# A change to a kernel

A Trainium2 kernel in raw Bass. Each change is traced through the code before it is run; then its result is given, and at the end why.

## The inputs

From the reference program:

~~~python
kernel_name = 'mk_conv_seq_d2_conv_nhwc64_r4_99efa2'
~~~

The reference program's inputs, by name, type and shape:

~~~text
x: float32 [4, 64, 64, 16]
L0_conv_g1: float32 [16]
L0_conv_b1: float32 [16]
L0_conv_g2: float32 [16]
L0_conv_b2: float32 [16]
L0_conv_w_te: float32 [16, 32]
L0_conv_b_te: float32 [32]
L0_conv_w_fc: float32 [64, 64]
L0_conv_b_fc: float32 [64]
L0_conv_w_tp: float32 [32, 16]
L0_conv_b_tp: float32 [16]
L0_conv_w_fe: float32 [16, 32]
L0_conv_b_fe: float32 [32]
L0_conv_w_dw: float32 [3, 3, 1, 32]
L0_conv_b_dw: float32 [32]
L0_conv_w_fp: float32 [32, 16]
L0_conv_b_fp: float32 [16]
L1_conv_w_hidden: float32 [16, 192]
L1_conv_w_qkv: float32 [3, 3, 192, 192]
L1_conv_w_out: float32 [64, 16]
L1_conv_ln1_scale: float32 [16]
L1_conv_ln1_bias: float32 [16]
L1_conv_ln2_scale: float32 [64]
L1_conv_ln2_bias: float32 [64]
~~~

## The kernel

This version passes the check below. Parts that the changes do not touch are left out, as marked.

~~~python
from contextlib import ExitStack
# ... lines 2 to 8 stand in the diff
P = 128
NB, S, C = 4, 64, 16
G2 = NB // 2
H0 = 32
U = S // 2 + 1
S2 = S + 2
HID = 192
CH = HID // 3
# ... lines 17 to 25 stand in the diff
NX = 4
NW = S // NX
WJ = NX + 2
KW = WJ * C + WJ
WARM = 7
FPN = 96
def columns(*sizes):
    at, place = 0, {}
    for name, n in sizes:
        place[name] = (at, at + n)
        at += n
    return place, at
FIRST, NFIRST = columns(("f1c", 2 * U), ("f1s", 2 * U), ("mask", 2 * NB), ("sign", 1))
MORE, NMORE = columns(("dre", S), ("dim", S), ("selre", S), ("selim", S), ("nselim", S), ("ev", 2 * S), ("e2", P), ("ident", P),
# ... lines 40 to 46 stand in the diff
def constants():
    first, more, taps = np.zeros((P, NFIRST)), np.zeros((P, NMORE)), np.zeros((C, NTAPC))
    def put(name, a):
# ... lines 50 to 54 left out
    th = 2 * np.pi * np.outer(n, np.arange(U)) / S
    eye2 = np.eye(2)
    put("f1c", np.einsum("ab,yu->aybu", eye2, np.cos(th)).reshape(P, 2 * U))
# ... lines 58 to 90 left out
    pr, pc = np.meshgrid(np.arange(8), np.arange(8), indexing="ij")
# ... lines 92 to 114 left out
def laid_out(i):
    w = np.zeros((P, NWTS), np.float32)
    def put(name, a, row=0, at=0):
# ... lines 118 to 144 left out
    for q in range(2):
        put("hid", i["L1_conv_w_hidden"][:, 96 * q:96 * q + 96].T, at=H0 * q)
    wq = i["L1_conv_w_qkv"].transpose(2, 1, 0, 3).reshape(2, HID // 2, TAPS * HID).transpose(1, 0, 2)
    norm2 = np.concatenate([np.broadcast_to(i["L1_conv_" + v], (P, CH)) for v in ("ln2_scale", "ln2_bias")], 1)
    return w, np.ascontiguousarray(wq), np.ascontiguousarray(norm2)
def two_blocks(nc, x, weights, wqkv, first, more, taps, ones_rows, norm2, out):
    with ExitStack() as ctx:
        def sb(name, shape, dtype=F32):
            return ctx.enter_context(nc.sbuf_tensor(name, shape, dtype))
        def sem(name):
            return ctx.enter_context(nc.semaphore(name))
# ... lines 156 to 162 stand in the diff
                if name in place:
                    lo, hi = place[name]
                    return k[0:min(rows, k.shape[0]), lo:hi]
        def vec(name, rows=P):
            n = WTS["vecs"][0] + VECS.index(name)
            return wt[0:rows, n:n + 1]
        xt = sb("xt", [P, G2, S, C])
        x1 = sb("x1", [P, G2, S, C])
        x2 = sb("x2", [P, G2, S, C])
        xc = sb("xc", [P, G2, S, C])
        sq = sb("sq", [P, G2, S, C])
        zp = sb("zp", [P, G2, S2, C])
        st = sb("st", [P, G2, 4, S])
        spec = sb("spec", [P, 2 * UV])
        f1 = spec[:, 0:UV].rearrange("p (u b c) -> p u b c", u=U, b=NB)
        hc = spec[:, UV:2 * UV]
        tr = sb("tr", [P, G2, 2, 10, S2])
        UW = S * S2
        arena = sb("arena", [P, 4 * UW])
        sp = arena[:, 0:UV]
        gl = arena[:, 2176:2176 + 4096].rearrange("p (i b n) -> p i b n", i=2, b=NB)
        ht = arena[:, 6272:6272 + 4096].rearrange("p (u n) -> p u n", u=S)
        yy = arena[:, 10368:10368 + 2048].rearrange("p (j q x) -> p j q x", j=4, q=8)
# ... lines 186 to 193 stand in the diff
        wmix2 = sb("wmix2", [P, 2 * C])
        feg = sb("feg", [C, H0])
        brep = sb("brep", [C, KW])
# ... lines 197 to 229 stand in the diff
        f1_mm, f1_dve, f1_act, f2_mm, f2_ev = map(sem, "f1_mm f1_dve f1_act f2_mm f2_ev".split())
        m1_half, m1_mm, gelu1, m2_mm, m2_ev, ht_mm, ht_ev = map(sem, "m1_half m1_mm gelu1 m2_mm m2_ev ht_mm ht_ev".split())
        i1_mm, i1_dve, i1_act, i2_mm, x1_done = map(sem, "i1_mm i1_dve i1_act i2_mm x1_done".split())
        xb_done, zp_zero, x1b_done, uw_zero = map(sem, "xb_done zp_zero x1b_done uw_zero".split())
        w_mm, w_act, w_dve = sem("w_mm"), sem("w_act"), sem("w_dve")
# ... lines 235 to 248 stand in the diff
        def planes(g):
            return sq[:, g].rearrange("p x c -> p (x c)").rearrange("p (c x) -> p c x", c=C)
        def f1_bank(j):
            return bank[(0, 1, 2, 3, 4, 0, 1, 2)[j]]
        def f1_evac(copy, j):
            g, c4 = divmod(j, 4)
            src = f1_bank(j)[:, 0:4 * 2 * U].rearrange("p (c b u) -> p c b u", c=4, b=2)
            return copy(f1[:, :, 2 * g:2 * g + 2, 4 * c4:4 * c4 + 4].rearrange("p u b c -> p c b u"), src)
        def mix_bank(n, turn):
            return bank[(4, 5, 6, 7, 0, 1)[(NB * n + turn) % 6]]
        def w_evac(copy, j):
            g, t4 = divmod(j, 4)
            src = bank[t4][0:WJ * C, :].rearrange("p (t b y) -> p t b y", t=4, b=2)
            return copy(uw[0:WJ * C, 4 * t4:4 * t4 + 4, 2 * g:2 * g + 2, 1:S + 1], src)
        def xs(h):
# ... lines 264 to 277 stand in the diff
            j, r = divmod(n, 4)
            w, b2 = divmod(j, 2)
            return w // 2, w % 2, b2, r // 2, r % 2
        def chunk_landed(engine, n):
# ... lines 282 to 293 stand in the diff
            return w // 2, slice(x0, x0 + 16)
        def unit_after(i):
            return 2 * (i // 4) + i % 4 - 2 if i >= 0 and i % 4 >= 2 else None
# ... lines 297 to 303 stand in the diff
        @block.sync
        def _(sp_):
            xin = x.rearrange("(g b) y x c -> g (b y) x c", g=G2)
            sp_.dma_start(xt[:, 0], xin[0]).then_inc(ld_x0, 16)
            sp_.dma_start(xt[:, 1], xin[1]).then_inc(ld_x1, 16)
            sp_.dma_start(km[:, :], more).then_inc(ld_more, 16)
            sp_.dma_start(wq[:, :, :, :].rearrange("p q t n -> p q (t n)"), wqkv).then_inc(ld_q, 16)
            sp_.dma_start(ln2[:, :, :].rearrange("p i c -> p (i c)"), norm2).then_inc(ld_n2, 16)
            sp_.wait_ge(wfold_ready, 1)
            for t in range(FULL):
                j, e = divmod(t, 2)
# ... lines 315 to 323 stand in the diff
                sp_.wait_ge(tr_ev, 2 * (g + 1))
# ... lines 325 to 336 stand in the diff
                sp_.wait_ge(st_dma[b // 2], 16 * PAD_STORES)
                slots = padded.rearrange("s c b n -> (s c) b n")
                for dy, (row, n) in enumerate(GROUPS):
                    dst = ui[row:row + n, 1 - b % 2].rearrange("p x t y -> p x (t y)")[:, :, at:at + w]
# ... lines 341 to 367 stand in the diff
                    sp_.wait_ge(tiled9, 8 * th + 4 * b2 + 4)
                    load_chunk(1, th, b2)
            ov = out.rearrange("(g b) y x c -> g (b y) x c", g=G2)
            for u in range(8):
                g, cols = unit_cols(u)
                sp_.wait_ge(out_add, u + 1)
                sp_.dma_start(ov[g, :, cols, :], ot[:, g, cols, :]).then_inc(out_st, 16)
            sp_.wait_ge(out_st, 16 * 8)
        @block.gpsimd
        def _(pool):
            pool.memset(eps[:, 0:1], EPS0).then_inc(ready0, 1)
            pool.memset(eps[:, 1:2], EPS1).then_inc(ready0, 1)
            pool.memset(ht[:, U:U + 8, :], 0.0).then_inc(ready0, 1)
            pool.memset(zp[:, :, 0:S2:S2 - 1, :], 0.0).then_inc(zp_zero, 1)
            pool.wait_ge(ld_first, 16)
# ... lines 383 to 389 stand in the diff
            def pool_link(ins_):
# ... lines 391 to 403 stand in the diff
                    pool.tensor_tensor(xt[:, g, xs(h)], xt[:, g, xs(h)], per_channel("b_tp"), ALU.add).then_inc(xb_done, 1)
            pool.wait_ge(m2_mm, 5)
            pool.memset(uw[0:WJ * C, :, :, 0:S2:S2 - 1], 0.0).then_inc(uw_zero, 1)
            for g in range(G2):
                for h in range(2):
                    pool.wait_ge(centred, half_no(1, g, h))
                    pool.tensor_tensor(x1[:, g, xs(h)], x1[:, g, xs(h)], per_channel("b_fp"), ALU.add).then_inc(x1b_done, 1)
            def along(i):
                return ln2[:, i:i + 1, :].broadcast_to([P, 8, CH])
            pool.wait_ge(ld_n2, 16)
            for i in range(15):
# ... lines 415 to 418 left out
                pool.tensor_tensor(y, y, v_of(i), ALU.mult).then_inc(gated, 1)
        @block.scalar
        def _(act):
# ... lines 422 to 428 left out
            def square(k, g, halves=(0, 1)):
                for h in halves:
                    act.wait_ge(centred, half_no(k, g, h))
                    act.activation(sq[:, g, xs(h)], xc[:, g, xs(h)], ACT.Square).then_inc(squared, 1)
            def deviation(k, g, halves=(0, 1)):
                for h in halves:
# ... lines 435 to 450 stand in the diff
            deviation(0, 0)
            square(0, 1)
            deviation(0, 1)
            for j in (1, 3):
                act.wait_ge(f1_mm, j + 1)
                f1_evac(act.copy, j).then_inc(f1_act, 1)
            act.wait_ge(ld_w, 16)
            act.wait_ge(ld_taps, 16)
            act.activation(feg[:, :], const("fe", C), ACT.Copy, scale=vec("g2", C)).then_inc(fe_ready, 1)
            act.activation(brep[:, :], const("onessel", C), ACT.Copy, scale=vec("b2", C)).then_inc(fe_ready, 1)
            act.wait_ge(ld_first, 16)
            act.activation(wmix2[:, :], const("tp"), ACT.Copy, scale=const("sign")).then_inc(mix_ready, 1)
            act.wait_ge(smix_done, 1)
            act.wait_ge(te_mm, 1)
            for b in range(NB):
                for s in range(2):
                    act.activation(wmix1[:, b, s, :], bank[7][:, 0:2 * H0], ACT.Copy,
                                   scale=smix[:, NB * s + b:NB * s + b + 1]).then_inc(mix_ready, 1)
            act.activation(hb[:, 0:1], bank[7][0:H0, 64:65], ACT.Identity, bias=vec("b_te", H0)).then_inc(act_chain, 1)
            act.wait_ge(act_chain, 1)
            act.activation(hb[:, 1:2], hb[:, 0:1], ACT.Copy, scale=float(S * S)).then_inc(mix_ready, 1)
            for j in (5, 7):
# ... lines 473 to 479 stand in the diff
                w = spans(n).stop - spans(n).start
                for turn, b in enumerate(QUADS):
                    act.wait_ge(m1_mm, NB * n + turn + 1)
                    if n >= 2:
                        act.wait_ge(m2_mm, n - 1)
                    act.activation(gl[:, n % 2, b, 0:w], mix_bank(n, turn)[:, 0:w], ACT.Gelu, bias=vec("b_fc")).then_inc(gelu1, 1)
            load_table(ACT.Sqrt)
            for j in (1, 2, 3):
                act.wait_ge(i1_mm, j + 1)
                act.copy(yy[:, j].rearrange("p q x -> p (q x)"), bank[j][:, :]).then_inc(i1_act, 1)
            square(1, 0)
            deviation(1, 0)
            for j in range(4):
# ... lines 493 to 495 left out
                w_evac(act.copy, j).then_inc(w_act, 1)
            for g in range(G2):
                load_table(ACT.Gelu)
                for j in range(4 * g, 4 * g + 4):
                    if j == 2:
                        load_table(ACT.Sqrt)
# ... lines 502 to 522 stand in the diff
                    for j in (4, 5):
# ... lines 524 to 542 stand in the diff
                    act.activation(stat[:, i % 2, 2, :], stat[:, i % 2, 1, :], ACT.Sqrt, bias=eps[:, 1:2], scale=1.0 / CH).then_inc(o_sd, 1)
                i = (n - 8) // 2
                if n % 2 == 0 and 0 <= i < 16:
# ... lines 546 to 564 stand in the diff
                    if i >= 1:
                        act.wait_ge(o_var, i)
                    act.activation(oq, oc[:, i % 3], ACT.Square).then_inc(o_squared, 1)
                u = unit_after((n - 9) // 2)
                if n % 2 == 1 and u is not None:
# ... lines 570 to 572 left out
                    act.copy(fin[:, 0].rearrange("p (x s y) -> p x s y", x=8, s=4),
                             bank[7][:, 0:256].rearrange("p (s x y) -> p x s y", s=4, x=8)).then_inc(pj_ev, 1)
        @block.vector
        def _(dve):
            done = [0]
            def link(ins_):
                ins_.then_inc(chain, 1)
                done[0] += 1
                dve.wait_ge(chain, done[0])
            def bc(a):
                return a.rearrange("p (x a) -> p x a", a=1).broadcast_to([P, S // 2, C])
            def centre(g, h, src):
                link(dve.tensor_reduce(out=st[:, g, 0, xs(h)], in_=src[:, g, xs(h)], axis=AX.X, op=ALU.add))
                dve.scalar_tensor_tensor(out=xc[:, g, xs(h)], in0=bc(st[:, g, 0, xs(h)]), scalar=-1.0 / C, in1=src[:, g, xs(h)],
                                         op0=ALU.mult, op1=ALU.add).then_inc(centred, 1)
            def variance(k, g):
                for h in range(2):
                    dve.wait_ge(squared, half_no(k, g, h))
                    dve.tensor_reduce(out=st[:, g, 1, xs(h)], in_=sq[:, g, xs(h)], axis=AX.X, op=ALU.add).then_inc(var_sum, 1)
            def normalise(k, g, dst):
                for h in range(2):
# ... lines 594 to 612 stand in the diff
            variance(0, 0)
            dve.wait_ge(ld_x1, 16)
            centre(1, 0, xt)
            normalise(0, 0, planes(0).rearrange("p c x -> p x c"))
            centre(1, 1, xt)
            variance(0, 1)
            normalise(0, 1, planes(1).rearrange("p c x -> p x c"))
# ... lines 620 to 636 left out
            dve.wait_ge(dw_w_mm, 1)
            dve.tensor_tensor(wdw[:, :, :, :].rearrange("p a b h -> p (a b) h"), const("dw", KW).rearrange("p (a h) -> p a h", h=H0),
                              bank[6][0:KW, 0:H0].rearrange("p (a h) -> p a h", a=1).broadcast_to([KW, 3 * NX, H0]), ALU.mult).then_inc(wdw_ready, 1)
            for g in range(G2):
                dve.wait_ge(xb_done, 2 * g + 2)
                for xh in range(2):
                    j = 2 * g + xh
                    cols = slice(32 * xh, 32 * xh + 32)
                    dve.wait_ge(i2_mm, j + 1)
                    o = dve.tensor_tensor(x1[:, g, cols, :], x1_bank(j)[:, :].rearrange("p (c x) -> p x c", c=C),
                                          xt[:, g, cols, :], ALU.add)
                    o.then_inc(x1_done, 1)
                    dve.wait_ge(x1_done, j + 1)
                    centre(g, xh, x1)
                if g == 0:
# ... lines 652 to 658 stand in the diff
                    tx = lambda a: a[:, g, 16 * t4:16 * t4 + 16, :].rearrange("p (t x) c -> p t (x c)", t=4)
                    if t4 == 0:
                        dve.wait_ge(x1b_done, 2 * g + 1)
# ... lines 662 to 664 left out
                    dve.tensor_tensor(tx(x2), bank[j][:, 0:4 * FPN].rearrange("p (t n) -> p t n", t=4)[:, :, 0:NX * C],
                                      tx(x1), ALU.add).then_inc(x2_done, 1)
# ... lines 667 to 698 stand in the diff
                    dve.wait_ge(o_sd, i + 1)
                    link(dve.reciprocal(s[:, 3, :], s[:, 2, :]))
                    o = dve.tensor_tensor(y, y, per_group(s[:, 3, :]), ALU.mult)
                    o.then_inc(o_norm, 1)
                    if i == 15:
                        dve.wait_ge(o_norm, 16)
                        for j, op in ((0, ALU.mult), (1, ALU.add)):
                            link(dve.tensor_tensor(y, y, ln2[:, j:j + 1, :].broadcast_to([P, 8, CH]), op))
                        dve.tensor_tensor(y, y, v_of(i), ALU.mult).then_inc(gated_last, 1)
                m = n - 1
                if 0 <= m < 32:
# ... lines 710 to 716 stand in the diff
                    dve.wait_ge(o_squared, i + 1)
                    dve.tensor_reduce(out=stat[:, i % 2, 1, :], in_=groups(oq), axis=AX.X, op=ALU.add).then_inc(o_var, 1)
                i = (n - 3) // 2
                if n % 2 == 1 and 0 <= i < 16:
# ... lines 721 to 723 left out
                    link(dve.tensor_reduce(out=stat[:, i % 2, 0, :], in_=groups(o_bank(i)), axis=AX.X, op=ALU.add))
                    dve.scalar_tensor_tensor(out=groups(oc[:, i % 3]), in0=per_group(stat[:, i % 2, 0, :]), scalar=-1.0 / CH, in1=groups(o_bank(i)),
                                             op0=ALU.mult, op1=ALU.add).then_inc(o_centred, 1)
                u = unit_after((n - 10) // 2)
                if n % 2 == 0 and u is not None:
                    g, cols = unit_cols(u)
                    res = lambda a: a[:, g, cols, :].rearrange("p (h x) c -> p x h c", h=2)
                    dve.wait_ge(pj_ev, u + 1)
                    link(dve.transpose(fin[:, 1], fin[:, 0]))
                    dve.tensor_tensor(res(ot), fin[:, 1].rearrange("p (x h c) -> p x h c", x=8, h=2), res(x2), ALU.add).then_inc(out_add, 1)
        @block.tensor
        def _(pe):
            mm = pe.matmul
            def keep_warm(times, a, free=6, cols=512):
                for _ in range(times):
                    mm(bank[free][:, 0:cols], a[:, 0:P], a[:, 0:cols], start=True, stop=True)
            pe.wait_ge(ready0, 3)
# ... lines 741 to 745 left out
            mm(bank[7][0:H0, 64:65], const("te", C), vec("b1", C), start=True, stop=True).then_inc(te_mm, 1)
# ... lines 747 to 752 left out
            def conv_weights():
# ... lines 754 to 759 left out
                for q in range(2):
                    last = mm(bank[5][0:32, 0:HID], hid[:, q, :], wq[:, q, FULL, :], start=(q == 0), stop=(q == 1))
                last.then_inc(wc_mm, 1)
            pe.wait_ge(ld_first, 16)
            for j in range(8):
# ... lines 765 to 774 left out
                for c in range(4):
                    for r, name in enumerate(("f1c", "f1s")):
                        last = mm(f1_bank(j)[64 * r:64 * r + 64, 2 * U * c:2 * U * (c + 1)], planes(g)[:, 4 * c4 + c, :], const(name),
# ... lines 778 to 782 left out
            for n in range(5):
                for u in range(8 * n, min(8 * n + 8, U)):
                    for r, name in enumerate(("dre", "dim")):
                        last = mm(bank[n][64 * r:64 * r + 64, S * (u % 8):S * (u % 8) + S],
                                  f1[:, u].rearrange("p b c -> p (b c)"), const(name), start=True, stop=True)
                last.then_inc(f2_mm, 1)
            def ht_step(m):
# ... lines 790 to 792 left out
                for u in range(8 * m, min(8 * m + 8, U)):
                    for r, name in enumerate(("selre", "selim") if u < U - 1 else ("nselim", "selre")):
                        last = mm(bank[3][64 * r:64 * r + 64, S * (u % 8):S * (u % 8) + S],
                                  hc[:, S * u:S * u + S], const(name), start=True, stop=True)
                last.then_inc(ht_mm, 1)
            def mix2(n):
# ... lines 799 to 802 left out
                for b in range(NB):
                    last = mm(bank[2][H0 * b:H0 * b + H0, 0:w], wmix2[:, :], gl[:, n % 2, b, 0:w], start=True, stop=True)
# ... lines 805 to 808 left out
            def mix1(n, again):
                w = spans(n).stop - spans(n).start
                for turn, b in enumerate(QUADS):
                    r = turn // 2 if not again else 1 - turn // 2
                    rows = slice(64 * r + 32 * (b // 2), 64 * r + 32 * (b // 2) + 32)
# ... lines 814 to 816 left out
                    last = mm(mix_bank(n, turn)[:, 0:w], wmix1[rows, b].rearrange("p s n -> p (s n)"), sp[rows, spans(n)],
# ... lines 818 to 823 left out
            for turn in range(NB):
                last = mm(mix_bank(0, turn)[:, 0:1], const("fc2", H0), hb[:, 1:2], start=True, stop=True)
# ... lines 826 to 841 left out
            def inverse_x(g):
                for j in range(2 * g, 2 * g + 2):
                    for c in range(8):
                        for b2 in range(2):
                            col = C * (2 * g + b2) + 8 * (j % 2) + c
                            for part in range(2):
                                at = 64 * b2 + 32 * part
                                last = mm(bank[j][at:at + 32, S * c:S * c + S], ht[:, part:part + 32, col],
                                          const("ev")[:, S * part:S * part + S], start=True, stop=True)
                    last.then_inc(i1_mm, 1)
            def inverse_y(g):
# ... lines 853 to 856 left out
                for j in range(2 * g, 2 * g + 2):
                    cols = slice(32 * (j % 2), 32 * (j % 2) + 32)
                    src = yy[:, 2 * g:2 * g + 2, :, cols].rearrange("p j q x -> p (j q) x")
# ... lines 860 to 865 left out
            def windows(g):
                pe.wait_ge(z_done, half_no(1, g, 1))
                for t4 in range(4):
                    if g == 1:
                        pe.wait_ge(x2_done, t4 + 1)
                    for t in range(4):
                        x0 = NX * (4 * t4 + t)
                        last = pe.transpose(bank[t4][0:WJ * C, P * t:P * t + P], zp[:, g, x0:x0 + WJ, :].rearrange("p x c -> p (x c)"),
                                            const("ident"))
                    last.then_inc(w_mm, 1)
            def depthwise(j):
# ... lines 877 to 887 left out
                for dy in range(3):
                    last = mm(bank[4 + t4][:, :], wdw[:, dy].rearrange("p x h -> p (x h)"), uw[0:KW, 4 * t4:4 * t4 + 4, 2 * g:2 * g + 2, dy:dy + S],
                              start=(dy == 0), stop=(dy == 2))
                last.then_inc(dw_mm, 1)
            def project(j):
                g, t4 = divmod(j, 4)
                pe.wait_ge(gelu2, j + 1)
                if j in (2, 3):
                    pe.wait_ge(x1_done, j + 1)
                for t in range(4):
# ... lines 898 to 910 stand in the diff
            pe.wait_ge(ld_ones, 16)
            depthwise(0)
# ... lines 913 to 917 left out
            for j in range(1, 4):
                project(j)
# ... lines 920 to 981 stand in the diff
                    w, p = divmod(u, 2)
                    pe.wait_ge(yt_ev, (n - 8) // 2 + 1)
                    if u >= 1:
                        pe.wait_ge(pj_ev, u)
                    for b2 in range(2):
                        for e in range(2):
                            q = 2 * b2 + e
                            last = mm(bank[7][32 * q:32 * q + 32, 0:256], const("wo"), yt[:, 2 * b2 + p, e, :], start=True, stop=True)
                    last.then_inc(pj_mm, 1)
# ... lines 991 to 1007 left out
~~~

## The check

Each version is built for the chip and then run in the instruction-level simulator with its race detector on. The run must end, and the outputs must be finite and agree with the reference within bounds. A version can fail by a data race, a semaphore race, a deadlock, NaN or inf, wrong values, a read of memory that it has not written, or a refusal by the build. The simulator fills memory that was never written with NaN and refuses most reads of bytes that still belong to an earlier tile.

## Change 1, to the kernel above

~~~diff
--- before.py
+++ after.py
@@ -2,7 +2,7 @@
 import numpy as np
 import concourse.bass as bass
 from concourse import mybir
-F32, BF16 = mybir.dt.float32, mybir.dt.bfloat16
+F32 = mybir.dt.float32
 ACT = mybir.ActivationFunctionType
 ALU = mybir.AluOpType
 AX = mybir.AxisListType
@@ -17,9 +17,8 @@
 SL, NC = 32, 30
 TAPS = 9
 SLOTS = 8 + 2
-PAD_STORES, PART_STORES, CHUNK_LOADS = 3, 6, 2 * 3
+PAD_STORES, CHUNK_LOADS = 3, 3 + 4
 FULL = P // C
-LANES = ((2, 9, 1, 1), (9, 10, 0, 2))
 GROUPS = ((0, 3 * C), (3 * C, 3 * C), (6 * C, 2 * C))
 UV = U * S
 EPS0, EPS1 = 1e-3, 1e-6
@@ -40,7 +39,6 @@
                       ("fq", P), ("fk", P), ("inv4", CH))
 TAPC, NTAPC = columns(("rep", KW), ("onessel", KW), ("one1", KW))
 QUADS = (0, 2, 1, 3)
-SPLIT = [(d, w) for w in range(3) for d in range(3) if (d, w) != (2, 2)]
 VECS = "b_te b1 g1 b_fc g2 b2 b_dw ln1_scale ln1_bias".split()
 WTS, NWTS = columns(("teT", NB * C), ("te", H0), ("fc", 4 * H0), ("fc2", 4 * H0), ("vecs", len(VECS)), ("tp", 2 * C), ("fe", H0),
                     ("bfe", H0), ("dw", 3 * NX * H0), ("wfp", FPN), ("wo", 2 * C), ("b_tp", C), ("b_fp", C), ("hid", 2 * H0))
@@ -156,7 +154,6 @@
         psum = ctx.enter_context(nc.psum_tensor("psum", [P, 8 * 512], F32))
         bank = [psum[:, 512 * i:512 * i + 512] for i in range(8)]
         padded = nc.dram_tensor("padded", (SLOTS, C, NB, 8 * S2), F32, kind="Internal").ap()
-        parts = nc.dram_tensor("parts", (NB, 8, 3, C, 8 * S2), BF16, kind="Internal").ap()
         kf, km, kt, wt = sb("kf", [P, NFIRST]), sb("km", [P, NMORE]), sb("kt", [C, NTAPC]), sb("wt", [P, NWTS])
         def const(name, rows=P):
             for place, k in ((FIRST, kf), (MORE, km), (TAPC, kt), (WTS, wt)):
@@ -186,8 +183,7 @@
         uw = arena[:, 0:NW * NB * S2].rearrange("p (t b y) -> p t b y", t=NW, b=NB)
         gd = arena[:, 4224:4224 + NW * NB * S].rearrange("p (t b y) -> p t b y", t=NW, b=NB)
         ui = arena[:, :].rearrange("p (i z n) -> p i z n", i=2, z=2)[:, :, 0, :].rearrange("p i (x t y) -> p i x t y", x=8, t=8)
-        ui9 = arena[:, 3 * UW:4 * UW].bitcast(BF16).rearrange("p (i x t y) -> p i x t y", i=2, x=8, t=8)
-        ui9_pairs = arena[:, 3 * UW:4 * UW].rearrange("p (i x t y) -> p i x t y", i=2, x=8, t=8)
+        ui9 = arena[:, :].rearrange("p (i z n) -> p i z n", i=2, z=2)[:, :, 1, :].rearrange("p i (x t y) -> p i x t y", x=8, t=8)
         smix = sb("smix", [P, 2 * NB])
         wmix1 = sb("wmix1", [P, NB, 2, 2 * H0])
         hb = sb("hb", [H0, 2])
@@ -197,33 +193,28 @@
         wdw = sb("wdw", [KW, 3, NX, H0])
         wq = sb("wq", [HID // 2, 2, TAPS, HID])
         wfold = x2[:, 0, :, :].rearrange("p x c -> p (x c)")[:, 0:2 * HID]
-        w9 = sb("w9", [C, 2, HID])
-        w9s = sb("w9s", [C, 3, HID], BF16)
         wc = sb("wc", [P, HID])
-        wc9 = sb("wc9", [P, HID], BF16)
-        tr9 = sb("tr9", [P, 2, 3, 10, S2], BF16)
+        wc9 = sb("wc9", [P, HID])
         eps = sb("eps", [P, 2 + 10])
         tile = sb("tile", [P, 2, 4, P])
-        tile9 = sb("tile9", [P, 2, 4, P // 2])
-        tile9_bf = tile9[:, :, :, :].rearrange("p i t n -> p (i t n)").bitcast(BF16).rearrange("p (i t n) -> p i t n", i=2, t=4)
+        tile9 = sb("tile9", [P, 2, P])
         ln2 = sb("ln2", [P, 2, CH])
         stat = sb("stat", [P, 2, 4, 8])
         flat = lambda a: a[:, :, :, :].rearrange("p g x c -> p (g x c)")
-        spare = arena[:, UW:2 * UW]
-        kh = spare[:, 0:1024].rearrange("p (i q n) -> p i q n", i=2, q=2)
-        pr = spare[:, 1024:2048].rearrange("p (i q n) -> p i q n", i=2, q=2)
-        yt = spare[:, 2048:4096].rearrange("p (i e n) -> p i e n", i=4, e=2)
+        kh = spec[:, 16 * HID:16 * HID + 1024].rearrange("p (i q n) -> p i q n", i=2, q=2)
+        pr = [flat(a)[:, 8 * HID:8 * HID + 512].rearrange("p (q n) -> p q n", q=2) for a in (x1, sq)]
+        yt = sb("yt", [P, 4, 2, 256])
         oc = flat(zp)[:, 0:3 * 512].rearrange("p (i n) -> p i n", i=3)
         oq = flat(zp)[:, 3 * 512:4 * 512]
         qkv = [a.rearrange("p (e t n) -> p e t n", e=2, t=4) for a in
                (spec[:, 0:8 * HID], spec[:, 8 * HID:16 * HID], flat(sq)[:, 0:8 * HID], flat(x1)[:, 0:8 * HID])]
-        fin = flat(sq)[:, 8 * HID:8 * HID + 512].rearrange("p (i n) -> p i n", i=2)
+        fin = sb("fin", [P, 2, 256])
         ot = xt
         ld_x0, ld_x1, ld_first, ld_more, ld_taps, ld_w, ld_q, ld_ones = map(
             sem, "ld_x0 ld_x1 ld_first ld_more ld_taps ld_w ld_q ld_ones".split())
-        ready0, zero9, tr_zero = sem("ready0"), sem("zero9"), sem("tr_zero")
-        smix_done, te_mm, dw_w_mm, wc_mm, wfold_ready, w9_ready, w9_split, wc_ld = map(
-            sem, "smix_done te_mm dw_w_mm wc_mm wfold_ready w9_ready w9_split wc_ld".split())
+        ready0, tr_zero, u9_zero = sem("ready0"), sem("tr_zero"), sem("u9_zero")
+        smix_done, te_mm, dw_w_mm, wc_mm, wfold_ready, w9_ready, wc_ld = map(
+            sem, "smix_done te_mm dw_w_mm wc_mm wfold_ready w9_ready wc_ld".split())
         fe_ready, mix_ready, wdw_ready, wo_ready = map(sem, "fe_ready mix_ready wdw_ready wo_ready".split())
         chain, act_chain, pool_chain = sem("chain"), sem("act_chain"), sem("pool_chain")
         centred, squared, var_sum, sd_done, z_done = map(sem, "centred squared var_sum sd_done z_done".split())
@@ -235,14 +226,12 @@
         dw_mm, gelu2, fp_mm, x2_done = sem("dw_mm"), sem("gelu2"), sem("fp_mm"), sem("x2_done")
         tr_mm, tr_ev = sem("tr_mm"), sem("tr_ev")
         st_dma = [sem(f"st_dma{g}") for g in range(G2)]
-        st9_dma = [sem(f"st9_dma{b}") for b in range(NB)]
-        part_act, part_dve = sem("part_act"), sem("part_dve")
         im_ld = [[sem(f"im_ld{b2}{th}") for th in range(2)] for b2 in range(2)]
         tiled, qkv_mm, qkv_ev = sem("tiled"), sem("qkv_mm"), sem("qkv_ev")
         f_mm, k_ev, prod, o_mm = sem("f_mm"), sem("k_ev"), sem("prod"), sem("o_mm")
         o_centred, o_squared, o_var, o_sd, o_norm, gated = map(sem, "o_centred o_squared o_var o_sd o_norm gated".split())
         yt_mm, yt_ev, pj_mm, pj_ev, out_add, out_st = map(sem, "yt_mm yt_ev pj_mm pj_ev out_add out_st".split())
-        ld_n2, gated_last, tiled9 = sem("ld_n2"), sem("gated_last"), sem("tiled9")
+        ld_n2, gated_last, tiled9, tap9_mm = sem("ld_n2"), sem("gated_last"), sem("tiled9"), sem("tap9_mm")
         block = ctx.enter_context(nc.Block())
         def spans(n):
             return slice(512 * n, min(512 * n + 512, UV))
@@ -264,14 +253,8 @@
             return slice(S // 2 * h, S // 2 * (h + 1))
         def half_no(k, g, h):
             return 2 * (G2 * k + g) + h + 1
-        def parts_ready(b):
-            return b + 3 + 2 * (b // 2)
-        def part_of(i, b2):
-            return tr9[:, b2, i, 1:9, 1:S + 1]
-        def left_of(g, b2):
-            return xc[:, g].rearrange("p x c -> p (x c)").rearrange("p (b t y) -> p b t y", b=2, t=8)[:, b2]
         def tr_bank(g, i):
-            return bank[(0, 6)[g] + i]
+            return bank[i] if g == 0 else bank[7]
         def x1_bank(j):
             return bank[(4, 5, 2, 3)[j]]
         def where(n):
@@ -282,12 +265,9 @@
             g, th, b2, _, _ = where(n)
             if n % 4 == 0:
                 engine.wait_ge(im_ld[b2][th], 16 * CHUNK_LOADS * (g + 1))
-        def gather_into(copy, dst, src, e, n):
+        def chunk_at(n):
             g, th, b2, p, yh = where(n)
-            for h in range(2):
-                a = src[:, 1 - b2, :, 4 * th + 2 * p + h, 4 * e * yh:4 * e * yh + 4 * e].rearrange("p x (t y) -> p t x y", t=4)
-                o = copy(dst[:, n % 2, 2 * h:2 * h + 2].rearrange("p a (q x y) -> p (a q) x y", q=2, x=8), a)
-            return o
+            return 1 - b2, 4 * th + 2 * p, 32 * yh
         def unit_cols(u):
             w, p = divmod(u, 2)
             x0 = 32 * (w % 2) + 16 * p
@@ -297,7 +277,7 @@
         def v_of(i):
             return qkv[i % 4][:, :, :, 2 * CH:3 * CH].rearrange("p e t c -> p (e t) c")
         def o_bank(i):
-            return bank[4 + i % 2]
+            return bank[6]
         def gd_of(j):
             g, t4 = divmod(j, 4)
             return gd[:, 4 * t4:4 * t4 + 4, 2 * g:2 * g + 2, :]
@@ -315,9 +295,9 @@
                 dx, dy = divmod(t, 3)
                 row = GROUPS[dy][0] + C * dx
                 sp_.dma_start(wc[row:row + C, :], wfold[32 * j:32 * j + C, HID * e:HID * e + HID]).then_inc(wc_ld, 16)
-            sp_.wait_ge(w9_split, 1)
-            for r, (_, part) in enumerate(SPLIT):
-                sp_.dma_start(wc9[C * r:C * r + C, :], w9s[:, part, :]).then_inc(wc_ld, 16)
+            sp_.wait_ge(w9_ready, 1)
+            for k in range(1, 4):
+                sp_.dma_start(wc9[32 * k:32 * k + C, :], wc9[0:C, :]).then_inc(wc_ld, 16)
             sp_.wait_ge(m2_mm, 5)
             sp_.dma_start(uw[WJ * C:KW, :, :, :].rearrange("p t b y -> p (t b y)"), ones_rows).then_inc(ld_ones, 16)
             def store_padded(g):
@@ -325,12 +305,6 @@
                 for s0, s1, lane, t0 in ((1, 9, 0, 1), (0, 1, 7, 0), (9, 10, 0, 2)):
                     sp_.dma_start(padded[s0:s1, :, 2 * g:2 * g + 2, :].rearrange("s c b n -> (s c) b n"),
                                   tr[C * lane:C * (lane + s1 - s0), g, :, t0:t0 + 8, :].rearrange("p b t y -> p b (t y)")).then_inc(st_dma[g], 16)
-            def store_parts(b):
-                sp_.wait_ge(part_dve, parts_ready(b))
-                for s0, s1, lane, t0 in LANES[0:1 if b == 0 else 2]:
-                    for i in range(3):
-                        sp_.dma_start(parts[b, s0 - 2:s1 - 2, i], tr9[C * lane:C * (lane + s1 - s0), b % 2, i, t0:t0 + 8, :]
-                                      .rearrange("p t y -> p (t y)")).then_inc(st9_dma[b], 16)
             def load_taps(b, th, done):
                 t0, t1 = 4 * th, 4 * th + 4
                 at, w = S2 * t0, S2 * (t1 - t0) - 2
@@ -341,27 +315,22 @@
                     src = bass.AP(padded.tensor, slots[0:1, b, dy + at:dy + at + w].offset, [[NB * 8 * S2, n], [C * NB * 8 * S2, 8], [1, w]])
                     sp_.dma_start(dst, src).then_inc(done, 16)
             def load_last(b, th, done):
-                t0, t1 = 4 * th, 4 * th + 4
-                at, w = S2 * t0, S2 * (t1 - t0) - 2
-                sp_.wait_ge(st9_dma[b], 16 * PART_STORES)
-                rows = parts[b].rearrange("s i c n -> (i c) s n")
-                for row, n in GROUPS:
-                    dst = ui9[row:row + n, 1 - b % 2].rearrange("p x t y -> p x (t y)")
-                    sp_.dma_start(dst[:, :, at:at + w], rows[0:n, :, 2 + at:2 + at + w]).then_inc(done, 16)
+                at, w = S2 * 4 * th, 2 * S2 + 48
+                for k in range(4):
+                    a, h = divmod(k, 2)
+                    start = at + S2 * h + C * a + 2
+                    dst = ui9[32 * k:32 * k + C, 1 - b % 2].rearrange("p x t y -> p x (t y)")
+                    sp_.dma_start(dst[:, :, at:at + w], padded[2:10, :, b, start:start + w].rearrange("s c n -> c s n")).then_inc(done, 16)
             def load_chunk(g, th, b2):
                 load_taps(2 * g + b2, th, im_ld[b2][th])
                 load_last(2 * g + b2, th, im_ld[b2][th])
             store_padded(0)
-            store_parts(0)
             load_chunk(0, 0, 0)
-            store_parts(1)
             sp_.wait_ge(fp_mm, 8)
             load_chunk(0, 0, 1)
             for b2 in range(2):
                 load_chunk(0, 1, b2)
             store_padded(1)
-            for b in (2, 3):
-                store_parts(b)
             for th in range(2):
                 for b2 in range(2):
                     sp_.wait_ge(tiled, 8 * th + 4 * b2 + 4)
@@ -383,7 +352,8 @@
             pool.wait_ge(ld_w, 16)
             pool.tensor_scalar(smix[:, :], const("mask"), vec("g1"), None, ALU.mult).then_inc(smix_done, 1)
             pool.memset(tr[:, :, :, :, :], 0.0).then_inc(tr_zero, 1)
-            pool.memset(tr9[:, :, :, :, :], 0.0).then_inc(zero9, 1)
+            pool.memset(arena[:, 3 * UW:4 * UW], 0.0).then_inc(u9_zero, 1)
+            pool.memset(arena[:, 2 * UW - P:2 * UW], 0.0).then_inc(u9_zero, 1)
             def per_channel(name):
                 return const(name).rearrange("p (a c) -> p a c", a=1).broadcast_to([P, S // 2, C])
             pool_links = [0]
@@ -391,13 +361,6 @@
                 ins_.then_inc(pool_chain, 1)
                 pool_links[0] += 1
                 pool.wait_ge(pool_chain, pool_links[0])
-            def split(left, a, part, signal):
-                pool_link(pool.tensor_copy(part[0], a))
-                pool_link(pool.tensor_tensor(left, a, part[0], ALU.subtract))
-                pool_link(pool.tensor_copy(part[1], left))
-                pool.tensor_tensor(part[2], left, part[1], ALU.subtract).then_inc(signal, 1)
-            pool.wait_ge(w9_ready, 1)
-            split(w9[:, 1, :], w9[:, 0, :], [w9s[:, i, :] for i in range(3)], w9_split)
             for g in range(G2):
                 for h in range(2):
                     pool.wait_ge(centred, half_no(0, g, h))
@@ -435,16 +398,6 @@
                     act.wait_ge(var_sum, half_no(k, g, h))
                     act.activation(st[:, g, 2, xs(h)], st[:, g, 1, xs(h)], ACT.Sqrt, bias=eps[:, k // 2:k // 2 + 1],
                                    scale=1.0 / C).then_inc(sd_done, 1)
-            def part(g, i, b2):
-                if i == 0:
-                    act.wait_ge(zero9, 1)
-                    act.wait_ge(tr_ev, 2 * g + 2)
-                    if g == 1:
-                        act.wait_ge(st9_dma[b2], 16 * PART_STORES)
-                    act.copy(part_of(0, b2), tr[:, g, b2, 1:9, 1:S + 1]).then_inc(part_act, 1)
-                else:
-                    act.wait_ge(part_dve, 4 * g + b2 + 1)
-                    act.copy(part_of(1, b2), left_of(g, b2)).then_inc(part_act, 1)
             act.wait_ge(ready0, 2)
             load_table(ACT.Sqrt)
             square(0, 0)
@@ -473,7 +426,7 @@
                 act.wait_ge(f1_mm, j + 1)
                 f1_evac(act.copy, j).then_inc(f1_act, 1)
             act.wait_ge(wc_mm, 1)
-            act.copy(w9[:, 0, :], bank[5][0:C, 0:HID]).then_inc(w9_ready, 1)
+            act.copy(wc9[0:C, :], bank[5][0:C, 0:HID]).then_inc(w9_ready, 1)
             act.copy(wfold[:, :], bank[6][:, 0:2 * HID]).then_inc(wfold_ready, 1)
             load_table(ACT.Gelu)
             for n in range(5):
@@ -502,21 +455,9 @@
                         square(1, 1)
                         deviation(1, 1)
                         load_table(ACT.Gelu)
-                    if j == 6:
-                        part(0, 0, 0)
-                        part(0, 0, 1)
-                        part(0, 1, 0)
-                    if j == 7:
-                        part(0, 1, 1)
                     act.wait_ge(dw_mm, j + 1)
                     act.activation(gd_of(j), bank[4 + j % 4][:, :].rearrange("p (t b y) -> p t b y", t=4, b=2),
                                    ACT.Gelu, bias=vec("b_dw")).then_inc(gelu2, 1)
-                if g == 1:
-                    s0, s1, lane, t0 = LANES[1]
-                    act.wait_ge(part_dve, parts_ready(0))
-                    for i in range(3):
-                        act.dma_start(parts[0, s0 - 2:s1 - 2, i], tr9[C * lane:C * (lane + s1 - s0), 0, i, t0:t0 + 8, :]
-                                      .rearrange("p t y -> p (t y)")).then_inc(st9_dma[0], 16)
                 load_table(ACT.Sqrt)
                 square(2, g, (0,))
                 if g == 0:
@@ -524,19 +465,20 @@
                         act.wait_ge(w_mm, j + 1)
                         w_evac(act.copy, j).then_inc(w_act, 1)
                 square(2, g, (1,))
-                deviation(2, g)
+                if g == 0:
+                    deviation(2, 0)
             def gather9(n):
+                i, t, y0 = chunk_at(n)
                 chunk_landed(act, n)
                 if n >= 2:
                     act.wait_ge(qkv_mm, n - 1)
-                gather_into(act.copy, tile9, ui9_pairs, 4, n).then_inc(tiled9, 1)
+                act.copy(tile9[0:3 * 32 + C, n % 2].rearrange("p (q x y) -> p q x y", q=2, x=8),
+                         ui9[0:3 * 32 + C, i, :, t, y0:y0 + 16].rearrange("p x (q y) -> p q x y", q=2)).then_inc(tiled9, 1)
+            act.wait_ge(u9_zero, 2)
             gather9(0)
             for n in range(32 + 9):
                 if n + 1 < 32:
                     gather9(n + 1)
-                if n in (6, 7):
-                    for b2 in range(2):
-                        part(1, n - 6, b2)
                 i = (n - 5) // 2
                 if n % 2 == 1 and 0 <= i < 16:
                     act.wait_ge(o_var, i + 1)
@@ -546,19 +488,20 @@
                     act.wait_ge(yt_mm, i + 1)
                     if i >= 4:
                         act.wait_ge(pj_mm, unit_after(i - 2 if i % 4 < 2 else i - 4) + 1)
-                    act.copy(yt[:, i % 4].rearrange("p e n -> p (e n)"), bank[6][:, :]).then_inc(yt_ev, 1)
+                    act.copy(yt[:, i % 4].rearrange("p e n -> p (e n)"), bank[7][:, :]).then_inc(yt_ev, 1)
                 if n < 32:
                     act.wait_ge(qkv_mm, n + 1)
                     if n >= 8:
                         act.wait_ge(gated, n // 2 - 3)
-                    act.copy(qkv[n // 2 % 4][:, n % 2].rearrange("p (a t) c -> p a (t c)", a=2),
-                             psum[:, 0:1024].rearrange("p (a n) -> p a n", a=2)[:, :, 0:2 * HID]).then_inc(qkv_ev, 1)
+                    act.copy(qkv[n // 2 % 4][:, n % 2], psum[:, 0:2048].rearrange("p (t n) -> p t n", t=4)[:, :, 0:HID]).then_inc(qkv_ev, 1)
+                if n == 0:
+                    deviation(2, 1)
                 m = n - 1
                 if 0 <= m < 32:
                     act.wait_ge(f_mm, m + 1)
                     if m >= 2:
                         act.wait_ge(prod, m - 1)
-                    act.copy(kh[:, m % 2], psum[:, 1024:2048].rearrange("p (q n) -> p q n", q=2)[:, :, 256:512]).then_inc(k_ev, 1)
+                    act.copy(kh[:, m % 2], psum[:, 2048:3072].rearrange("p (q n) -> p q n", q=2)[:, :, 256:512]).then_inc(k_ev, 1)
                 i = (n - 4) // 2
                 if n % 2 == 0 and 0 <= i < 16:
                     act.wait_ge(o_centred, i + 1)
@@ -594,19 +537,10 @@
                     dve.wait_ge(sd_done, half_no(k, g, h))
                     link(dve.reciprocal(st[:, g, 3, xs(h)], st[:, g, 2, xs(h)]))
                     dve.tensor_tensor(dst[:, xs(h)], xc[:, g, xs(h)], bc(st[:, g, 3, xs(h)]), ALU.mult).then_inc(z_done, 1)
-            def split(g):
-                dve.wait_ge(tr_mm, 2 * g + 2)
-                for b2 in range(2):
-                    dve.wait_ge(part_act, 4 * g + b2 + 1)
-                    dve.tensor_tensor(left_of(g, b2), tr[:, g, b2, 1:9, 1:S + 1], part_of(0, b2), ALU.subtract).then_inc(part_dve, 1)
-                for b2 in range(2):
-                    dve.wait_ge(part_act, 4 * g + b2 + 3)
-                    dve.tensor_tensor(part_of(2, b2), left_of(g, b2), part_of(1, b2), ALU.subtract).then_inc(part_dve, 1)
-            def bordered(g):
-                for i in range(2):
-                    dve.wait_ge(tr_mm, 2 * g + i + 1)
-                    dve.tensor_scalar(tr[:, g, :, 1 + 4 * i:5 + 4 * i, 1:S + 1], tr_bank(g, i)[:, :].rearrange("p (t b y) -> p b t y", t=4, b=2),
-                                      vec("ln1_scale"), vec("ln1_bias"), ALU.mult, ALU.add).then_inc(tr_ev, 1)
+            def bordered(g, i):
+                dve.wait_ge(tr_mm, 2 * g + i + 1)
+                dve.tensor_scalar(tr[:, g, :, 1 + 4 * i:5 + 4 * i, 1:S + 1], tr_bank(g, i)[:, :].rearrange("p (t b y) -> p b t y", t=4, b=2),
+                                  vec("ln1_scale"), vec("ln1_bias"), ALU.mult, ALU.add).then_inc(tr_ev, 1)
             dve.wait_ge(ld_x0, 16)
             for h in range(2):
                 centre(0, h, xt)
@@ -652,7 +586,7 @@
                     dve.wait_ge(zp_zero, 1)
                 variance(1, g)
                 normalise(1, g, zp[:, g, 1:S + 1])
-            dve.wait_ge(wc_ld, 16 * (FULL + len(SPLIT)))
+            dve.wait_ge(wc_ld, 16 * (FULL + 3))
             for g in range(G2):
                 for j in range(4 * g, 4 * g + 4):
                     t4 = j % 4
@@ -667,32 +601,38 @@
                     if j % 2 == 1:
                         dve.wait_ge(x2_done, j + 1)
                         centre(g, t4 // 2, x2)
-                variance(2, g)
-                normalise(2, g, xc[:, g])
                 if g == 0:
+                    variance(2, 0)
+                    normalise(2, 0, xc[:, 0])
                     for j in (6, 7):
                         dve.wait_ge(w_mm, j + 1)
                         w_evac(dve.tensor_copy, j).then_inc(w_dve, 1)
                     dve.wait_ge(tr_zero, 1)
-                    bordered(0)
-                    split(0)
+                    for i in range(2):
+                        bordered(0, i)
             def gather(n):
                 chunk_landed(dve, n)
                 if n >= 2:
                     dve.wait_ge(qkv_mm, n - 1)
-                gather_into(dve.tensor_copy, tile, ui, 8, n).then_inc(tiled, 1)
+                b, t, y0 = chunk_at(n)
+                for h in range(2):
+                    o = dve.tensor_copy(tile[:, n % 2, 2 * h:2 * h + 2].rearrange("p a (q x y) -> p (a q) x y", q=2, x=8),
+                                        ui[:, b, :, t + h, y0:y0 + 32].rearrange("p x (t y) -> p t x y", t=4))
+                o.then_inc(tiled, 1)
             def groups(a):
                 return a.rearrange("p (t c) -> p t c", t=8)
             def per_group(a):
                 return a.rearrange("p (t a) -> p t a", a=1).broadcast_to([P, 8, CH])
             gather(0)
             for n in range(32 + 11):
-                if n == 7:
-                    split(1)
                 if n + 1 < 32:
                     gather(n + 1)
                 if n == 0:
-                    bordered(1)
+                    variance(2, 1)
+                if n == 1:
+                    normalise(2, 1, xc[:, 1])
+                if n in (3, 5):
+                    bordered(1, (n - 3) // 2)
                 i = (n - 5) // 2
                 if n % 2 == 1 and 0 <= i < 16:
                     y, s = groups(oc[:, i % 3]), stat[:, i % 2]
@@ -710,7 +650,7 @@
                     dve.wait_ge(k_ev, m + 1)
                     if m >= 2:
                         dve.wait_ge(o_mm, m - 1)
-                    dve.tensor_tensor(pr[:, m % 2], psum[:, 1024:2048].rearrange("p (q n) -> p q n", q=2)[:, :, 0:256],
+                    dve.tensor_tensor(pr[m % 2], psum[:, 2048:3072].rearrange("p (q n) -> p q n", q=2)[:, :, 0:256],
                                       kh[:, m % 2], ALU.mult).then_inc(prod, 1)
                 i = (n - 4) // 2
                 if n % 2 == 0 and 0 <= i < 16:
@@ -898,13 +838,12 @@
                     last = mm(bank[j][:, FPN * t:FPN * (t + 1)], gd[:, 4 * t4 + t, 2 * g:2 * g + 2, :].rearrange("p b y -> p (b y)"),
                               const("wfp"), start=True, stop=True)
                 last.then_inc(fp_mm, 1)
-            def channel_major(g):
-                for i in range(2):
-                    pe.wait_ge(z_done, half_no(2, g, i))
-                    for t in range(4):
-                        x0 = 8 * (4 * i + t)
-                        last = pe.transpose(tr_bank(g, i)[:, P * t:P * t + P], xc[:, g, x0:x0 + 8, :].rearrange("p x c -> p (x c)"), const("ident"))
-                    last.then_inc(tr_mm, 1)
+            def channel_major(g, i):
+                pe.wait_ge(z_done, half_no(2, g, i))
+                for t in range(4):
+                    x0 = 8 * (4 * i + t)
+                    last = pe.transpose(tr_bank(g, i)[:, P * t:P * t + P], xc[:, g, x0:x0 + 8, :].rearrange("p x c -> p (x c)"), const("ident"))
+                last.then_inc(tr_mm, 1)
             pe.wait_ge(i1_act, 3)
             windows(0)
             pe.wait_ge(uw_zero, 1)
@@ -920,62 +859,75 @@
             windows(1)
             depthwise(4)
             depthwise(5)
-            channel_major(0)
+            for i in range(2):
+                channel_major(0, i)
             depthwise(6)
             project(4)
             depthwise(7)
             for j in range(5, 8):
                 project(j)
-            keep_warm(5, km, 2)
-            pe.wait_ge(x2_done, 8)
-            channel_major(1)
-            keep_warm(1, km, 2)
+            keep_warm(2, km, 2)
             pe.wait_ge(tr_ev, 2)
-            pe.wait_ge(wc_ld, 16 * (FULL + len(SPLIT)))
+            pe.wait_ge(wc_ld, 16 * (FULL + 3))
+            def conv_last_tap(n):
+                pe.wait_ge(tiled9, n + 1)
+                if n >= 1:
+                    pe.wait_ge(qkv_ev, n)
+                for k in range(4):
+                    rows = slice(32 * k, 32 * k + C)
+                    last = mm(bank[k][:, 0:HID], tile9[rows, n % 2, :], wc9[rows, :], start=True, stop=False)
+                last.then_inc(tap9_mm, 1)
+            conv_last_tap(0)
             for n in range(32 + 9):
                 if n < 32:
                     pe.wait_ge(tiled, n + 1)
-                    pe.wait_ge(tiled9, n + 1)
-                    if n >= 1:
-                        pe.wait_ge(qkv_ev, n)
+                    pe.wait_ge(tap9_mm, n + 1)
                     for a in range(2):
                         for h in range(2):
-                            dst = bank[a][:, HID * h:HID * h + HID]
-                            mm(dst, tile[:, n % 2, 2 * h + a, :], wc[:, :], start=True, stop=False)
-                            last = mm(dst, tile9_bf[:, n % 2, 2 * h + a, :], wc9[:, :], start=False, stop=True)
+                            last = mm(bank[2 * a + h][:, 0:HID], tile[:, n % 2, 2 * h + a, :], wc[:, :], start=False, stop=True)
                     last.then_inc(qkv_mm, 1)
                 m = n - 1
                 if 0 <= m < 32:
                     pe.wait_ge(qkv_ev, m + 1)
+                    if m == 0:
+                        pe.wait_ge(x2_done, 8)
                     if m >= 1:
                         pe.wait_ge(prod, m)
                     for part, name in enumerate(("fq", "fk")):
                         for q in range(2):
                             rows = slice(64 * q, 64 * q + 64)
-                            last = mm(bank[2 + q][:, 256 * part:256 * part + 256], const(name)[rows],
+                            last = mm(bank[4 + q][:, 256 * part:256 * part + 256], const(name)[rows],
                                       qkv[m // 2 % 4][rows, m % 2, :, CH * part:CH * part + CH], start=True, stop=True)
                     last.then_inc(f_mm, 1)
+                if n + 1 < 32:
+                    conv_last_tap(n + 1)
                 m = n - 2
                 if 0 <= m < 32:
                     i, e = divmod(m, 2)
                     pe.wait_ge(prod, m + 1)
-                    if e == 0 and i >= 2:
-                        pe.wait_ge(o_centred, i - 1)
+                    if e == 0 and i >= 1:
+                        pe.wait_ge(o_centred, i)
                     for q in range(2):
-                        last = mm(o_bank(i)[64 * q:64 * q + 64, 256 * e:256 * e + 256], const("inv4"), pr[:, m % 2, q, :], start=True, stop=True)
+                        last = mm(o_bank(i)[64 * q:64 * q + 64, 256 * e:256 * e + 256], const("inv4"), pr[m % 2][:, q, :], start=True, stop=True)
                     last.then_inc(o_mm, 1)
+                if n in (2, 4):
+                    if n == 4:
+                        pe.wait_ge(tr_ev, 3)
+                    channel_major(1, (n - 2) // 2)
                 i = (n - 7) // 2
                 if n % 2 == 1 and 0 <= i < 16:
                     if i == 0:
                         pe.wait_ge(tr_ev, 4)
                     else:
                         pe.wait_ge(yt_ev, i)
+                        if unit_after(i - 1) is not None:
+                            pe.wait_ge(pj_ev, unit_after(i - 1) + 1)
                     if i < 15:
                         pe.wait_ge(gated, i + 1)
                     else:
                         pe.wait_ge(gated_last, 1)
                     for t in range(4):
-                        last = pe.transpose(bank[6][:, P * t:P * t + P], oc[:, i % 3, P * t:P * t + P], const("ident"))
+                        last = pe.transpose(bank[7][:, P * t:P * t + P], oc[:, i % 3, P * t:P * t + P], const("ident"))
                     last.then_inc(yt_mm, 1)
                 u = unit_after((n - 8) // 2)
                 if n % 2 == 0 and u is not None:
~~~

### Trace

1. The hunks in order.
- BF16, LANES, SPLIT, `parts` and the split buffers go. `CHUNK_LOADS` becomes 7.
- `ui9` becomes a float32 view of `arena` (regions UW..2UW and 3UW..4UW).
- `wc9` and `tile9` become float32. `kh` moves to `spec`, `pr` to `x1`/`sq`, and `yt` and `fin` are new tensors. `u9_zero` and `tap9_mm` are new semaphores.
- `tr_bank` becomes banks 0, 1 or 7, and `o_bank` becomes bank 6.
- sync: three `wc9` replicas, and four DMAs per `load_last` from `padded`.
- gpsimd: two memsets of `arena`; the split goes.
- scalar: parts go, `gather9` changes, `deviation(2, 1)` moves to n=0, yt evacuation reads bank 7, QKV evacuation reads banks 0-3, k reads banks 4-5.
- vector: `variance(2, 1)` and `normalise(2, 1)` move into the loop, and `bordered(1, i)` goes to n=3 and n=5 there.
- tensor: `conv_last_tap`, `channel_major(g, i)`, and new banks and waits.

2. Space. Bytes removed per partition: w9 1536, w9s 1152, tr9 2·3·10·66·2 = 7920, tile9 2048→1024. Added: wc9 384→768, yt 4·2·256·4 = 8192, fin 2048. The net is 1008 bytes less. `kh` ends at 3072+1024 = 4096, below 2·UV = 4224. `pr` ends at 1536+512 = 2048, the size of `x1` and `sq`.

3. Does the ninth tap address the right data? k = 2a+h, `start = at + S2*h + C*a + 2`, w = 132+48 = 180. For th=1, k=3: 264+66+16+2 = 348, and 348+180 = 528 = 8·66, exactly the slot. Reads reach `at`+132+48 at most. The main tap puts `tile[.., 2h+a]` in `bank[2a+h]`, so bank k matches lane group k. Slots 2..9 and offset 2 are tap (2,2). This closes.

4. Chunk loads. Three from GROUPS plus four is 7 = `3 + 4`, and the wait is 16·7·(g+1). g=1 loads follow `tiled` and `tiled9`, so counts cannot mix. `wc_ld` is FULL+3: eight plus the range(1, 4) replicas. Lane 0 of `wc9` is covered because sync waits `w9_ready` before the replicas.

5. Does a `ui9` load overwrite `gd` (arena 4224..8320)? b2=0 goes to index 1, at 12672..16896. b2=1 goes to index 0, at 4224..8448, after `sp_.wait_ge(fp_mm, 8)`, by when project(7) has read `gd`. This closes.

6. PSUM. `conv_last_tap(n+1)` waits `qkv_ev` n+1 before banks 0-3. Row tiles k=0..3 each write their own bank, and the full matmuls wait `tap9_mm`, n+1. Start=True falls once per bank, on the tap, so the later start=False adds. Banks 4-5 first wait `x2_done` 8. Bank 6 waits `o_centred` i. Bank 7 alternates transposes and projections: the transpose waits `yt_ev` i and `pj_ev` for unit_after(i-1), and the projection waits `yt_ev`. `channel_major(1, 1)` at n=4 waits `tr_ev` 3, and the i=0 transpose at n=7 waits `tr_ev` 4.

7. Deadlock. dve n=0 gives `var_sum` 12; scalar n=0 evacuates QKV 0 and then gives `sd_done`; dve n=1 gives `z_done` 11 and 12; pe n=2 transposes; dve n=3 gives `tr_ev` 3; pe n=4; dve n=5 gives `tr_ev` 4; pe n=7. In a middle trip, pe n=2i+9 waits `pj_ev`, which scalar gives at the same n after QKV and k copies whose matmuls pe issued earlier in that trip. No cycle appears. In the last trips i=15 uses `gated_last`, unchanged.

8. Buffer reuse. `pr[0]` in `x1` is first written after `f_mm` 1, which follows `x2_done` 8. `pr[1]` in `sq` is written at n=2, after `variance(2, 1)` was read through (`sd_done` at n=1 needs `var_sum`). `xc[:, 1]` is overwritten only after `squared`.

9. The new gpsimd memsets. Just after `smix_done` and the `tr` memset:
`pool.memset(arena[:, 3 * UW:4 * UW], 0.0)` covers 12672..16896. `yy` ends at 12416, so no early tenant is there. The sync load into it comes after `tr_ev` 2, which dve gives after waiting `xb_done` 4, issued by gpsimd after the memset.

10. `pool.memset(arena[:, 2 * UW - P:2 * UW], 0.0)` covers 8448-128 = 8320 to 8448. Who else owns these columns? `ht = arena[:, 6272:6272 + 4096]`, u rows of 64. 8320-6272 = 2048, so the memset covers u=32 and u=33. u=32 is U-1, a real spectrum row: `ht_step` with m=4 makes it (`u < U - 1 else`), its evacuation raises `ht_ev`, and `inverse_x` reads `ht[:, part:part + 32, col]`, with part=1 reaching u=32.

11. Is the memset ordered before that evacuation? Its own signal `u9_zero` is waited only by `act.wait_ge(u9_zero, 2)`, before `gather9(0)`, far after. Earlier gpsimd signals (`ready0`, `zp_zero`, `smix_done`, `tr_zero`) are raised before this memset and prove nothing about it. Later ones that other engines wait for are `xb_done` (the printed wait is in the x1 loop with `i2_mm`, downstream of ht), `uw_zero`, `x1b_done` and `gated`, all needed later still. The evacuation itself is left out, but it is unchanged code and cannot wait on the new semaphore; nothing printed suggests a wait on `xb_done` there.

12. Is it ordered the other way? Before the memset gpsimd waits for `ld_first` and `ld_w` in the printed lines, not for `ht_ev` or `i1_mm`. By contrast the `uw` memset sits behind `m2_mm` 5. So two writes of arena 8320..8384, from gpsimd and from the evacuating engine, and TensorE's reads, have no order. The Trainium skill's overview says engines run independently and meet only through semaphores. In time the memset probably lands first, so values would likely survive; the missing order remains.

13. Unwritten bytes. `gather9` reads partitions 0..111, idle lanes included. Index 0's deepest column is 4224+7·528+6·66+48 = 8364, covered by old `gd` and `ht`/memset data; index 1 is zeroed. Idle lanes feed no matmul rows.

14. Weighing: addressing, counts, banks and waits close. The 8320..8448 memset against `ht` row 32 is unordered on every schedule. The forecast is a data race report; the residual doubt is an unseen wait ordering ht evacuation after gpsimd.

Verdict before the run: it fails with a data race (chance of passing: 17 in 100).

### Result

The version failed with a data race.

~~~text
RaceCondition: Single-core race (core 0)
WRITE(arena) without proper synchronization with prior op READ(arena) which is PE instruction #7, but this WRITE is only synchronized with PE instructions through #0.
Prior Instruction I-1493 :  PE Matmult out=[dt.float32@psum_set+3072:[[4096, 128], [1, 512]]] in=[dt.float32@arena_set+8384:[[16896, 128], [1, 512]], dt.float32@arena_set+8384:[[16896, 128], [1, 128]]] start_tensor_calc=True stop_tensor_calc=True tile_size=(128, 128) tile_position=(0, 0) 
Current Instruction I-181 :  PL Memset out=[dt.float32@arena_set+8320:[[16896, 128], [1, 128]]] mode=Const constant=0  update:S[u9_zero]++1
~~~

## Trying a fix

The write is the Pool memset of `arena[:, 2 * UW - P:2 * UW]`, columns 8320 to 8448, at +8320. The read is a PE matmul of 512 columns from +8384. `ht` starts at 6272, so 6272 + 33·64 = 8384 is `ht[:, U:U + 8, :]`, zeroed before `ready0` 3. Its output +3072 is bank 6, the default of `keep_warm`, so the left-out call is likely a warm-up. Steps 10 to 12 found this memset unordered, but stressed row u=32; the message meets u=33. A repair needs finite idle lanes in `ui9` index 0 without an early write into `ht`. `gd` already fills 4224 to 8320, `ht` row 32 fills 8320 to 8384 on all partitions that `inverse_x` reads, and the first `ht` memset fills the rest. Removing the redundant memset suffices. The wait then counts 1.

~~~diff
--- before.py
+++ after.py
@@ -354,5 +354,4 @@
             pool.memset(tr[:, :, :, :, :], 0.0).then_inc(tr_zero, 1)
             pool.memset(arena[:, 3 * UW:4 * UW], 0.0).then_inc(u9_zero, 1)
-            pool.memset(arena[:, 2 * UW - P:2 * UW], 0.0).then_inc(u9_zero, 1)
             def per_channel(name):
                 return const(name).rearrange("p (a c) -> p a c", a=1).broadcast_to([P, S // 2, C])
@@ -475,5 +474,5 @@
                 act.copy(tile9[0:3 * 32 + C, n % 2].rearrange("p (q x y) -> p q x y", q=2, x=8),
                          ui9[0:3 * 32 + C, i, :, t, y0:y0 + 16].rearrange("p x (q y) -> p q x y", q=2)).then_inc(tiled9, 1)
-            act.wait_ge(u9_zero, 2)
+            act.wait_ge(u9_zero, 1)
             gather9(0)
             for n in range(32 + 9):
~~~

No late Pool write into `ht` remains, and `u9_zero` now has one increment and a wait for 1. The deepest index 0 read ends at 8364, inside bytes written by `ht` row 32. The other memset starts at 12672, above `yy`, which ends at 12416. The risk is that the left-out evacuation skips some partitions, or that a second fault was hidden; the printed reads of `inverse_x` make the first unlikely. Chance of passing: 84 in 100.

The patched version passed the check.

The run confirms that the kernel passes without this memset and with a wait for 1; the patched version was not run on a chip. It cures the fault and adds no order. It gives up only the second zeroing: the idle lanes of `tile9` copy leftovers that no matmul reads. The try guessed, and said so, that the left-out call is a warm-up; that the left-out evacuation fills row 32 rests on `inverse_x`.

## Why change 1 failed

The rule, that a write needs a semaphore after earlier reads of the same bytes on another engine, comes from the message and the Trainium skill's overview. Before the change, gpsimd's only printed `arena` write after the `ht` zeroing was the `uw` memset, behind `m2_mm` and clear of `ht`.

The reported pair writes zeros over zeros, so it would spoil nothing. The same memset against `ht` row 32 could lose data on a chip if it ran late and no left-out wait orders the two (not run).

The trace in hindsight. Steps 10 to 12 decided it, and what they found of the memset's missing order holds.

The pair differs, though. Step 10 named "u=32 and u=33" and followed only row 32, while the message reports the earlier conflict, a PE read from row 33. Step 11 rested on left-out evacuation lines, and the row 32 pair stays unconfirmed by the message; the patched version lacks the memset, so it has neither pair. Its pass supports steps 2 to 8 on space, chunk loads, banks and deadlock, and step 13 on the idle lanes.

To carry over. When a new memset covers part of a shared arena, list every view over those columns, including scratch rows used only for warm-up matmuls. For each, find the order, direct or through a chain of semaphores, that puts its earlier reads and writes before the new write and its later ones after it.
